# A change to a kernel

A Trainium2 kernel in raw Bass. Each change is traced through the code before it is run; then its result is given, and at the end why.

## The inputs

From the reference program:

~~~python
kernel_name = 'mk_seq_postln_d1_jaxref_r8_d602ba'
_drawn_inputs = setup_inputs
def setup_inputs(seed: int=0):
    np.random.seed(seed)
    _w = jnp.asarray
    def _L0_attn_setup():
        import jax, jax.numpy as jnp
        import numpy as np
        DIM = 128
        N_HEADS = 16
        B, T = (2, 256)
        key = jax.random.key(seed)
        ks = jax.random.split(key, 9)
        s = 1.0 / np.sqrt(DIM)
        return {'x': jax.random.normal(ks[0], (B, T, DIM), dtype=jnp.float32), 'Wq': jax.random.normal(ks[1], (DIM, DIM), dtype=jnp.float32) * s, 'bq': jnp.zeros((DIM,), dtype=jnp.float32), 'Wk': jax.random.normal(ks[2], (DIM, DIM), dtype=jnp.float32) * s, 'bk': jnp.zeros((DIM,), dtype=jnp.float32), 'Wv': jax.random.normal(ks[3], (DIM, DIM), dtype=jnp.float32) * s, 'bv': jnp.zeros((DIM,), dtype=jnp.float32), 'Wo': jax.random.normal(ks[4], (DIM, DIM), dtype=jnp.float32) * s, 'bo': jnp.zeros((DIM,), dtype=jnp.float32)}
    _L0_attn_in = _L0_attn_setup()
    def _L0_ffn_setup():
        import jax, jax.numpy as jnp
        import numpy as np
        B, S, D, E, F = (2, 128, 128, 14, 256)
        key = jax.random.key(seed)
        k0, k1, k2, k3 = jax.random.split(key, 4)
        h = jax.random.normal(k0, (B, S, D), jnp.float32)
        gate_w = jax.random.normal(k1, (E, D), jnp.float32) * 0.02
        w1 = jax.random.normal(k2, (E, D, F), jnp.float32) * (1.0 / np.sqrt(D).astype(np.float32))
        b1 = jnp.zeros((E, F), jnp.float32)
        w2 = jax.random.normal(k3, (E, F, D), jnp.float32) * (1.0 / np.sqrt(F).astype(np.float32))
        b2 = jnp.zeros((E, D), jnp.float32)
        return {'h': h, 'gate_w': gate_w, 'w1': w1, 'b1': b1, 'w2': w2, 'b2': b2}
    _L0_ffn_in = _L0_ffn_setup()
    _d = {'L0_attn_x': _L0_attn_in['x'], 'L0_attn_Wq': _L0_attn_in['Wq'], 'L0_attn_bq': _L0_attn_in['bq'], 'L0_attn_Wk': _L0_attn_in['Wk'], 'L0_attn_bk': _L0_attn_in['bk'], 'L0_attn_Wv': _L0_attn_in['Wv'], 'L0_attn_bv': _L0_attn_in['bv'], 'L0_attn_Wo': _L0_attn_in['Wo'], 'L0_attn_bo': _L0_attn_in['bo'], 'L0_ffn_gate_w': _L0_ffn_in['gate_w'], 'L0_ffn_w1': _L0_ffn_in['w1'], 'L0_ffn_b1': _L0_ffn_in['b1'], 'L0_ffn_w2': _L0_ffn_in['w2'], 'L0_ffn_b2': _L0_ffn_in['b2']}
    _x0 = _d['L0_attn_x']
    _d['L0_attn_x'] = jax.random.normal(jax.random.fold_in(jax.random.key(seed), 1), (8, 512, 128), dtype=_x0.dtype)
    del _x0
    return _d
def setup_inputs(seed=0):
    import zlib
    import numpy as np
    out = dict(_drawn_inputs(seed))
    spreads = {'L0_attn_bq': (0.0, 0.63),
     'L0_attn_bk': (0.0, 0.8),
     'L0_attn_bv': (0.0, 0.1),
     'L0_attn_bo': (0.0, 0.1),
     'L0_ffn_b1': (0.0, 0.348),
     'L0_ffn_b2': (0.0, 0.1)}
    factors = {}
    for name, (base, spread) in spreads.items():
        noise = np.random.default_rng([zlib.crc32(name.encode()), seed]).standard_normal(out[name].shape)
        drawn = base * np.exp(spread * noise) if base else spread * noise
        out[name] = jnp.asarray(drawn.astype(out[name].dtype))
    for name, factor in factors.items():
        out[name] = (out[name] * factor).astype(out[name].dtype)
    return out
~~~

## The kernel

This version passes the check below. Parts that the changes do not touch are left out, as marked.

~~~python
from contextlib import ExitStack
import concourse.bass as bass
from concourse import mybir
ALU = mybir.AluOpType
ACT = mybir.ActivationFunctionType
AX = mybir.AxisListType
F32 = mybir.dt.float32
F32R = mybir.dt.float32r
BF16 = mybir.dt.bfloat16
I32 = mybir.dt.int32
def post_ln_attention_moe(nc, x, xT, WqT, bq, WkT, bk, WvT, bv, WoT, bo, gateT, w1, b1T, w2, b2, out):
    B, T, D = x.shape
    P = 128
    H = 16
    HD = D // H
    NQ = T // P
    NG = H // 4
    E, _, F = w1.shape
    FC = F // P
    NTOK = B * T
    TILES = NTOK // P
    TOPK = 2
    REG = NTOK + P
    ROW = D + 4
    DUMP = E * REG
    STEP = 16
    LAG = 2
    LOOK = 4
    WR = 4
    B1_AT, W2_AT, B2_AT, WCOLS = F, F + FC, 2 * F + FC, 2 * F + FC + D
    FIN = 4
    NT = NTOK * TOPK // P + E - 1
    KNOWN = B - 2
    FULL = 32
    assert FULL <= (KNOWN * T * TOPK - E * (P - 1)) // P
    SCALE = 1.0 / float(D) ** 0.5
    EPS = 1e-5
    NEG = -1e30
    NBANK = 10
    NUNIT = 5
    EB = NQ * E
    with ExitStack() as ctx:
        def sb(name, shape, dt=F32):
            return ctx.enter_context(nc.sbuf_tensor(name, shape, dt))
        def sem(name):
            return ctx.enter_context(nc.semaphore(name))
        dq = nc.dram_tensor("dq", [H, HD, 8, T], BF16).ap()
        dk = nc.dram_tensor("dk", [2, H, HD, 8, T], BF16).ap()
        xs_dram = nc.dram_tensor("xs_dram", [DUMP + P, ROW], F32).ap()
        o_dram = nc.dram_tensor("o_dram", [TOPK * NTOK, D], F32).ap()
# ... lines 51 to 57 left out
        DG = D + E
# ... lines 59 to 79 left out
        TB = T // 32
# ... lines 81 to 90 left out
        vpe = sb("vpe", [P, NQ])
        mhalf = sb("mhalf", [P, NQ])
        moff = sb("moff", [P, NQ])
        x1s = [[sb(f"x1_{parity}_{choice}", [P, NQ, ROW]) for choice in ("first", "second")]
# ... lines 95 to 130 left out
        PICK = 8
        PICKS = ((0, 1, 2), (0, 2), (0, 4), (0,))
        PICK_OF = {("q", 1): (0, 0), ("q", 2): (1, 3), ("q", 3): (3, 4), ("k", 1): (0, 2), ("k", 2): (2, 1), ("k", 3): (3, 0)}
# ... lines 134 to 137 left out
        diag = probs[:].rearrange("p u h t -> p (u h t)")[:, STEP * D:(STEP + B * TOPK * NQ) * D].rearrange(
            "p (q k i w) -> p q k i w", q=B, k=TOPK, i=NQ)
        fin_o = experts[:].rearrange("p e f -> p (e f)")[:, 0:B * NQ * TOPK * D].rearrange(
            "p (u i k d) -> p u i k d", u=B, i=NQ, k=TOPK)
        fin = qst[:].rearrange("p c e t -> p (c e t)").bitcast(F32).rearrange("p (u t) -> p u t", u=FIN)
        fin_st = sb("fin_st", [P, 2, NQ, 6])
        fin_mv = sb("fin_mv", [P, 4, NQ, 2])
        fin_rs = sb("fin_rs", [P, 4, NQ])
        fin_off = sb("fin_off", [P, 4, NQ])
        psum = ctx.enter_context(nc.psum_tensor("psum", [P, 8, T], F32))
        ps_s = psum[:, 0:4, :].rearrange("p (s k) t -> p s k t", s=2)
        ps_t = psum[:, 4:6, :]
        ps_o = psum[:, 6, :]
        ps_m = psum[:, 7, :]
        S = {n: sem(n) for n in """
            const_loaded weights_loaded experts_loaded bias_placed tab_T
            picks_ready picked stacked_act stacked_dve
            idents_ready masks_ready iota_ready const_ready scratch_src scratch_set
            st_zeroed xT_loaded xTv_loaded x_loaded xbo_ready
            q_parts k_parts q_left k_left q_stored k_stored m_high m_split
            m_rows st_filled exp_done s_filled s_reduced masked
            pv_first pv_filled rz_ready o_ready
            gate_loaded wo_loaded bias_means gate_centred w_turned w_turned_out wo_gated gate_folded bv_widened bo_folded lg_copied lg_link
            stats_ready aggr_ready vpe_ready rstd_ready moff_link moff_ready x1_ready x1_ids x1b_ready xr_copied
            top_link hot_ready rank_link pos_ready slot_ready
            gate_exp first_link tab_link free_known tables_ready padded gate_link
            xsT_filled xsT_copied w_copied h_filled gelu_done y_filled y_copied
            diag_ready summed clipped residual_pool residual_dve fin_stats fin_aggr fin_terms fin_rstd fin_off
            fin_ready
            """.split()}
        ITEMS = ("m", "ot", "q", "k", "va", "vb", "on", "woa", "wob", "rk")
        filled = {n: sem(n + "_filled") for n in ITEMS if n not in ("ot", "on")}
        drained = {n: sem(n + "_drained") for n in ITEMS if n not in ("q", "k")}
        xs_loaded = [sem(f"xs_loaded_{r}") for r in range(STEP)]
        scattered = [sem(f"scattered_{parity}") for parity in ("even", "odd")]
        y_scattered = [sem(f"y_scattered_{r}") for r in range(STEP)]
        o_loaded = [sem(f"o_loaded_{q}") for q in range(B)]
        o_loaded_rest = sem("o_loaded_rest")
        out_stored = sem("out_stored")
        qk_loaded = [sem(f"qk_loaded_{c}") for c in range(NG)]
        MISC = {
            (0, 2): "q", (0, 9): "va",
            (1, 1): "vb", (1, 3): "woa", (1, 5): "wob",
            (3, 2): "k", (3, 9): "rk"}
        PART_STEP = 2
        UNIT_AT = {1: 0, 3: 1, 5: 2, 7: 3, 9: 4}
        UNIT_PARTS = ([(0, 3, 0)], [(1, 3, 0)], [(0, 2, 0), (0, 0, 3 * P)], [(1, 2, 0), (1, 0, 3 * P)],
                      [(0, 1, 0), (1, 1, 2 * P)])
        M_AT = 3
        PV_AT = {6: (0,), 9: (1, 3, 2)}
        PV_MASKS = {0: 4, 1: 4, 3: 5, 2: 6}
        OT_AT = 0
        FOLD_AT = {0: 0, 3: 1, 6: 2}
        SHARED_AT = {(1, 4): "woa", (1, 6): "wob", (3, 9): "rk"}
        STATS_AT = {(1, 5): (0, 1), (1, 7): (2, 3)}
        AGGR_AT = (1, 8)
        LOGITS_AT = (2, 2)
        LN_AT = {(2, 6): (0, 1), (2, 8): (2, 3)}
        TOP_AT = {(2, 4): (0,), (2, 6): (1,), (2, 8): (2,), (3, 1): (3,), (3, 2): (4,), (3, 4): (5,), (3, 6): (6,)}
        RANK_AT = {(0, 1): (0,), (0, 3): (1,), (0, 5): (2,)}
        NTOP = 13
        LAST = {
# ... lines 200 to 207 left out
        TABLE_AT = ((2, 6), (3, 2), (3, 6), (3, 7))
        BIAS_AT = (0, 3)
        SCATTER_AT = {(0, 1): (0, 1), (1, 0): (2,), (1, 1): (3,), (2, 0): (4, 5), (2, 1): (6, 7)}
        def live(b):
            return 0 <= b < B
        def closing(b):
            return b == B - 1
        def misc_of(b):
            return LAST["misc"] if closing(b) else MISC
        def ahead(b, c, n):
            return b + (c + n) // NG, (c + n) % NG
        def owner(b, c, item):
            if item == "m":
                bb, cc = ahead(b, c, 1)
                return bb, cc, bb * NG + cc
            bb = b + {"q": 1, "k": 2, "va": 0, "vb": 0}.get(item, -1)
            return bb, None, bb
        ORDER = sorted(MISC)
        def before(b, c, k):
            n = ORDER.index((3, 9) if misc_of(b)[c, k] == "rk" else (c, k))
            bb = b
            for _ in range(3 * len(ORDER)):
                n -= 1
                if n < 0:
                    n, bb = len(ORDER) - 1, bb - 1
                item = MISC[ORDER[n]]
                ob, _, count = owner(bb, ORDER[n][0], item)
                if live(ob):
                    return item, count + 1
            return None
        def batches(body):
            for b in range(-1, B + 1):
                body(b, b % 2)
        def lookup(engine, row, top, j):
            at = j if j < FULL else j - FULL
            _, found = nc.values_load_multi_w_load_instructions(
                tile_ei[j >= FULL][row:row + 1, at:at + LOOK], engines=(engine,), min_val=0, max_val=top,
                skip_runtime_bounds_check_because="the table's entries are clamped as they are made")
            return found
        def y_bank(j):
            return psum[:, 4 + (j % 2 if j < FULL else j % 4), 0:D]
        TAIL = {
            "pe": {(0, 5): (0, 1), (0, 7): (2,), (0, 9): (3,), (1, 0): (4, 5), (1, 4): (6,),
                   (1, 6): (7, 8, 9, 10, 11)},
            "act": {(0, 5): (0, 1, 2, 3), (1, 0): (4, 5), (1, 4): (6, 7, 8), (2, 4): (9, 10), (3, 2): (11,)},
            "dve": {(0, 9): (4,), (1, 1): (5, 6), (1, 5): (7,), (1, 9): (8,), (2, 5): (9,), (2, 9): (10,),
                    (3, 3): (11,), (3, 7): (12,)}}
        DVE_AHEAD = 4
        SPREADS = ((0, 1), (2, 3), (4, 5), (6,), (7,))
        POOL_ADDS = {0: 0, 2: 0, 4: 1}
        TAIL_STEPS = {"pe": 12, "act": 12, "dve": 13}
        TABLE_STEP = 13
        TAKE_STEP = 16
        OUT_AHEAD = 4
        OUT_FIRST = 9
        FIRST_STEPS = 16
        TAB_STEPS = 13
        DIAG_FROM = 14
        def tile_live(j, count=NT):
            return 0 <= j < count
        def seg(g, j):
            h = g % 2
            at = {0: h * T, 1: 2 * T + h * T, 3: 2 * T + h * T + 3 * P, 2: 4 * T + h * 2 * P}[j]
            return at, T - P * j
        def pad_rows(eng, engine, first, end):
            eng.wait_ge(S["free_known"], 1)
            _, rows = nc.values_load_multi_w_load_instructions(
                first_free[0:1, first:end], engines=(engine,), min_val=0, max_val=DUMP,
                skip_runtime_bounds_check_because="a region holds every token and a tile more")
            for row in rows:
                eng.dma_start(xs_dram[bass.ds(row, P), :], pad[:]).then_inc(S["padded"], 16)
        block = ctx.enter_context(nc.Block())
        @block.sync
        def _(sp):
            sp.dma_start(xT_sb[:], xT[0]).then_inc(S["xT_loaded"], 16)
            for dst, src in ((wq_sb, WqT), (wk_sb, WkT), (bq_sb, bq), (bk_sb, bk)):
                sp.dma_start(dst[:], src).then_inc(S["const_loaded"], 16)
            sp.wait_ge(S["scratch_src"], 5)
# ... lines 286 to 288 left out
            def load_weights():
                sp.dma_start(xTv_sb[:], xT[0]).then_inc(S["xTv_loaded"], 16)
                sp.dma_start(wv_sb[:, 0:D], WvT).then_inc(S["weights_loaded"], 16)
            def load_wo():
                for g in range(4):
                    for dst, src in ((wo_sb[32 * g:32 * g + 32, 0:D], WoT), (bv_sb[32 * g:32 * g + 32, :], bv)):
                        sp.dma_start(dst, src.rearrange("(c g d) n -> g c (d n)", c=NG, g=4)[g]
                                     ).then_inc(S["wo_loaded"], 16)
                sp.dma_start(bo_bc[:], bo.to_broadcast([P, D])).then_inc(S["wo_loaded"], 16)
            def load_biases():
                sp.dma_start(b1_sb[:], b1T).then_inc(S["experts_loaded"], 16)
                sp.dma_start(experts[:, :, B2_AT:WCOLS],
                             b2.to_broadcast([P, E * D]).rearrange("p (e d) -> p e d", e=E)
                             ).then_inc(S["experts_loaded"], 16)
            def load_experts(part):
                if part == 0:
                    sp.dma_start(experts[:, :, 0:F], w1.rearrange("e d f -> d e f")).then_inc(S["experts_loaded"], 16)
                else:
                    ch = part - 1
                    sp.dma_start(experts[:, :, W2_AT + P * ch:W2_AT + P * ch + D],
                                 w2.rearrange("e (c p) d -> c p e d", c=FC)[ch]).then_inc(S["experts_loaded"], 16)
# ... lines 310 to 322 left out
            def store_part(b, name, n, odd):
                d = (dq if name == "q" else dk[odd]).rearrange("h d r t -> (h d) r t")
                if name == "q":
                    rows = {1: d[:, 0:3], 2: d[:, 3:6:2], 3: d[:, 4:5]}[n]
                else:
                    rows = {1: d[:, 2:5], 2: d[:, 1:6:4], 3: d[:, 0:1]}[n]
                sp.wait_ge(S[name + "_parts"], 3 * b + n)
                first = 4 * HD if b == 0 else 0
                sp.dma_start(rows[first:P], part[f"{name}_{n}"][first:P, :].unsqueeze(1).to_broadcast(
                    [P - first, rows.shape[1], T])).then_inc(S[name + "_stored"], 16)
            def store_parts(b, name, odd):
                if name == "q" or not (b == 1):
                    for cc in range(NG):
                        taken = b if name == "q" else b - 1
                        if cc == 0:
                            taken = taken - 1
                        if not (taken == 0):
                            sp.wait_ge(qk_loaded[cc], taken * 48)
                for n in (1, 2, 3):
                    store_part(b, name, n, odd)
            def load_tiles(first, end):
                for j in range(first, end):
                    if (j - first) % LOOK == 0:
                        found = lookup(mybir.EngineType.SP, 1, DUMP, j)
                    if j >= STEP:
                        sp.wait_ge(y_scattered[j % STEP], 16 * (j // STEP))
                    sp.dma_start(xs[:, j % STEP, :], xs_dram[bass.ds(found[(j - first) % LOOK], P), :]
                                 ).then_inc(xs_loaded[j % STEP], 16)
# ... lines 351 to 408 left out
            def load_results(q, rows, loaded):
                per = TOPK * len(rows)
                sp.dma_start(fin_o[:, q, rows[0]:rows[-1] + 1, :, :].rearrange("p i k d -> p (i k) d"),
                             o_dram[q * T * TOPK:(q + 1) * T * TOPK, :].rearrange("(p r) d -> p r d", p=P)
                             [:, TOPK * rows[0]:TOPK * rows[0] + per, :]).then_inc(loaded, 16)
            def store_results(q, rows):
                sp.dma_start(out[q].rearrange("(i p) d -> p i d", p=P)[:, rows[0]:rows[-1] + 1, :],
                             xr[:, q * T:(q + 1) * T].rearrange("p (i d) -> p i d", i=NQ)[:, rows[0]:rows[-1] + 1, :]
                             ).then_inc(out_stored, 16)
# ... lines 418 to 431 left out
        def _(pool):
# ... lines 433 to 476 left out
            pool.iota(reg0[:], [[REG, E]], base=0, channel_multiplier=0,
                      allow_small_or_imprecise_dtypes=True).then_inc(S["iota_ready"], 1)
            pool.memset(mhalf[:], -0.5).then_inc(S["iota_ready"], 1)
            def reciprocal_spread(b):
                pool.wait_ge(S["aggr_ready"], NQ * (b + 1))
                pool.tensor_scalar(vpe[:], mv[:, :, 1], EPS, None, ALU.add).then_inc(S["vpe_ready"], 1)
                pool.tensor_scalar(moff[:], mv[:, :, 0], -1.0, None, ALU.mult).then_inc(S["moff_link"], 1)
                pool.wait_ge(S["vpe_ready"], b + 1)
                pool.tensor_tensor(rstd[:], vpe[:], mhalf[:], ALU.pow).then_inc(S["rstd_ready"], 1)
                pool.wait_ge(S["rstd_ready"], b + 1)
                pool.wait_ge(S["moff_link"], b + 1)
                pool.tensor_tensor(moff[:], moff[:], rstd[:], ALU.mult).then_inc(S["moff_ready"], 1)
            def body(b, odd):
                for c in range(NG):
# ... lines 491 to 521 left out
            def add_bias(b):
                pool.wait_ge(S["x_loaded"], 16 * (b + 1))
                if not (b == 0):
                    pool.wait_ge(drained["wob"], b)
                else:
                    pool.wait_ge(S["bo_folded"], 2)
                pool.tensor_tensor(xbo[:], xb[:], bo_bc[:].unsqueeze(1).to_broadcast([P, NQ, D]),
                                   ALU.add).then_inc(S["xbo_ready"], 1)
            def place_ids(b, odd):
                if not (b < 2):
                    pool.wait_ge(scattered[odd], (b - odd) * (NQ * TOPK * 8))
                if not (b == 0):
                    pool.wait_ge(S["slot_ready"], b)
                for k in range(TOPK):
                    pool.tensor_copy(x1s[odd][k][:, :, D:D + 1].bitcast(I32), slot[:, k, :].unsqueeze(2)
                                     ).then_inc(S["x1_ids"], 1)
                pool.wait_ge(S["x1_ids"], TOPK * (b + 1))
                pool.tensor_scalar(slot[:], slot[:], float(T * TOPK), None, ALU.add).then_inc(S["slot_ready"], 1)
            def send_rows(b, c, p, odd):
                at = LAST["scatter"] if closing(b) else SCATTER_AT
                if (c, p) in at and live(b - 2):
                    send(b - 2, odd, at[c, p])
            def send(b, odd, these):
                if 0 in these:
                    pool.wait_ge(S["pos_ready"], b + 1)
                    pool.wait_ge(S["x1_ids"], TOPK * (b + 1))
                    pool.wait_ge(S["x1b_ready"], b + 1)
                for n in these:
                    k, i = n // NQ, n % NQ
                    pool.indirect_dma_start(
                        xs_dram, bass.IndirectOffsetOnAxis(pos[:, odd, k, i:i + 1], 0), x1s[odd][k][:, i, :], None,
                        bounds_check=DUMP - 1).then_inc(scattered[odd], 16)
            def put_out(first, end):
                for j in range(first, end):
                    u = j % STEP
                    pool.wait_ge(S["y_copied"], j + 1)
                    pool.indirect_dma_start(
                        o_dram, bass.IndirectOffsetOnAxis(xs[:, u, D:D + 1].bitcast(I32), 0), y_sb[:, u, :], None,
                        bounds_check=TOPK * NTOK - 1, oob_is_err=False).then_inc(y_scattered[u], 16)
            batches(body)
            put_out(OUT_FIRST, NT)
            pool.wait_ge(S["xr_copied"], 16 * B)
            def add_rows(q):
                pool.wait_ge(S["clipped"], q + 1)
                rows = xr[:, q * T:(q + 1) * T]
                pool.tensor_tensor(rows, rows, fin[:, q % FIN, :], ALU.add).then_inc(S["residual_pool"], 1)
            def spread(n):
                these = SPREADS[n]
                at, count = these[0] % 4, len(these)
                pool.wait_ge(S["fin_aggr"], NQ * (these[-1] + 1))
                if these[0] >= 4:
                    pool.wait_ge(S["fin_ready"], 2 * (these[-1] - 3))
                rs, off, mv_of = (t[:, at:at + count] for t in (fin_rs, fin_off, fin_mv))
                pool.tensor_scalar(rs, mv_of[:, :, :, 1], EPS, None, ALU.add).then_inc(S["fin_terms"], 1)
                pool.tensor_scalar(off, mv_of[:, :, :, 0], -1.0, None, ALU.mult).then_inc(S["fin_terms"], 1)
                pool.wait_ge(S["fin_terms"], 2 * n + 2)
                pool.tensor_tensor(rs, rs, mhalf[:].unsqueeze(1).to_broadcast([P, count, NQ]), ALU.pow
                                   ).then_inc(S["fin_rstd"], 1)
                pool.wait_ge(S["fin_rstd"], n + 1)
                pool.tensor_tensor(off, off, rs, ALU.mult).then_inc(S["fin_off"], 1)
            for n in range(len(SPREADS)):
                for q, ahead_of in POOL_ADDS.items():
                    if ahead_of == n:
                        add_rows(q)
                spread(n)
        @block.scalar
        def _(act):
            def exp_bank(b, c, k):
                n = (b * NG + c) * NBANK + k
                act.wait_ge(S["st_filled"], n + 1)
                if k == 0 and not (b * NG + c < 2):
                    act.wait_ge(S["pv_first"], b * NG + c - 1)
                if k == 2 and not (b * NG + c < 2):
                    act.wait_ge(S["pv_filled"], b * NG + c - 1)
                p, kk = k // 5, k % 5
                act.activation(probs[:, c % 2, p, kk * T:(kk + 1) * T], ps_t[:, k % 2, :], ACT.Exp,
                               scale=SCALE).then_inc(S["exp_done"], 1)
            def take_part(b, name, n, bank):
                if n == 1:
                    act.wait_ge(filled[name], b + 1)
                    if b == 0:
                        act.wait_ge(S["const_loaded"], 64)
                    else:
                        act.wait_ge(S[name + "_stored"], b * 48)
                else:
                    act.wait_ge(S[name + "_left"], 2 * b + n - 1)
                act.activation(part[f"{name}_{n}"][:], bank, ACT.Identity,
                               bias=(bq_sb if name == "q" else bk_sb)[:, 0:1]).then_inc(S[name + "_parts"], 1)
            def keep_values(b, item, odd):
                first = 0 if item == "va" else 2
                halves = ps_m[:, 0:2 * DG].rearrange("p (i w) -> p i w", i=2)
                act.wait_ge(filled[item], b + 1)
                if b == 0:
                    act.wait_ge(S["const_ready"], 4)
                act.activation(vst[:, first:first + 2, :, 0:HD],
                               halves[:, :, 0:D].rearrange("p i (h d) -> p i h d", d=HD), ACT.Copy)
                act.activation(x_lg[:, odd, first:first + 2, :], halves[:, :, D:DG], ACT.Copy
                               ).then_inc(drained[item], 1)
            def layernorm_rows(b, rows, odd):
                if not (b < 2):
                    act.wait_ge(scattered[odd], (b - odd) * (NQ * TOPK * 8))
                    act.wait_ge(S["xr_copied"], 16 * (b - 1))
                act.wait_ge(S["moff_ready"], b + 1)
                for i in rows:
                    act.activation(x1s[odd][0][:, i, 0:D], y[:, i, :], ACT.Identity, bias=moff[:, i:i + 1],
                                   scale=rstd[:, i:i + 1]).then_inc(S["x1_ready"], 1)
            def body(b, odd):
                for c in range(NG):
                    for k in range(NBANK):
                        if k == M_AT + 1 and live(owner(b, c, "m")[0]):
                            _, oc, n = owner(b, c, "m")
                            act.wait_ge(filled["m"], n + 1)
                            if not (n < 2):
                                act.wait_ge(S["m_rows"], 32 * (n - 1))
                            act.activation(nmpart[:, oc % 2, :], ps_o[0:32, 0:P], ACT.Copy).then_inc(drained["m"], 1)
                        if k == M_AT + (1 if b == -1 else 3) and live(owner(b, c, "m")[0]):
                            _, oc, n = owner(b, c, "m")
# ... lines 639 to 650 left out
                        if (c, k) == (LAST["copy"] if closing(b) else (3, 1)) and live(b - 1):
                            act.wait_ge(S["x1_ready"], NQ * b)
                            act.activation(x1s[1 - odd][1][:, :, 0:D], x1s[1 - odd][0][:, :, 0:D], ACT.Copy
                                           ).then_inc(S["x1b_ready"], 1)
                        if b == B and (c, k) == (0, 0):
# ... lines 656 to 671 left out
            for e in range(2):
                act.wait_ge(S["picked"], 1 + e)
                act.activation(kst[0:64, 0, 0, e, :], psum[0:64, 5 + e, :], ACT.Identity, bias=k_ones[0:64, 0:1]
                               ).then_inc(S["stacked_act"], 1)
            act.wait_ge(S["picked"], 4)
            act.activation(qst[:, 0, 1, :], ps_t[:, 0, :], ACT.Copy).then_inc(S["stacked_act"], 1)
            def step(j):
                if tile_live(j):
                    u = j % STEP
                    act.wait_ge(S["xsT_filled"], j + 1)
                    if j >= 2:
                        act.wait_ge(S["h_filled"], j - 1)
                    act.activation(xsT[:, u % 2, :], psum[:, u % 2, 0:P], ACT.Copy).then_inc(S["xsT_copied"], 1)
                j -= 1
                if tile_live(j):
                    u = j % STEP
                    act.wait_ge(S["h_filled"], j + 1)
                    if j >= 2:
                        act.wait_ge(S["y_filled"], j - 1)
                    for ch in range(FC):
                        last = act.activation(hT_sb[:, u % 2, P * ch:P * ch + P], psum[:, 2 + u % 2, P * ch:P * ch + P],
                                              ACT.Gelu, bias=w_cur[:, u % WR, B1_AT + ch:B1_AT + ch + 1])
                    last.then_inc(S["gelu_done"], 1)
            batches(body)
            act.wait_ge(S["top_link"], NTOP * B)
            act.activation(lgm[:], lgm[:], ACT.Exp).then_inc(S["gate_exp"], 1)
            act.activation(dm[:], dm[:], ACT.Exp).then_inc(S["gate_exp"], 1)
            def diagonal(n):
                q, k, i = n // (TOPK * NQ), n // NQ % TOPK, n % NQ
                act.activation(diag[:, q, k, i, :], ident[:], ACT.Copy,
                               scale=gw[:, 4 + k, q * NQ + i:q * NQ + i + 1]).then_inc(S["diag_ready"], 1)
            for j in range(TAIL_STEPS["act"], NT + 1):
                step(j)
                if j == DIAG_FROM:
                    act.wait_ge(S["gate_link"], 8)
                if DIAG_FROM <= j < DIAG_FROM + B * TOPK * NQ:
                    diagonal(j - DIAG_FROM)
            for q in range(B):
                act.wait_ge(S["fin_off"], 1 + [q in these for these in SPREADS].index(True))
                for n in range(NQ):
                    rows = xr[:, q * T + P * n:q * T + P * n + P]
                    last = act.activation(rows, rows, ACT.Identity, bias=fin_off[:, q % 4, n:n + 1],
                                          scale=fin_rs[:, q % 4, n:n + 1])
                    if n % 2:
                        last.then_inc(S["fin_ready"], 1)
        @block.tensor
        def _(pe):
            def score_unit(b, c, u):
                n = (b * NG + c) * NUNIT + u
                if c == 0 and b == 0:
                    if u < 2:
                        pe.wait_ge(S["stacked_act"], 1 + 2 * u)
                        pe.wait_ge(S["stacked_dve"], 2 + u)
                elif u == 0:
                    pe.wait_ge(qk_loaded[c], 48 * (b + 1 if c else b))
                if n == 1:
                    pe.wait_ge(S["gate_centred"], 1)
                if not (n < 2):
                    pe.wait_ge(S["s_reduced"], n - 1)
                for h in range(2):
                    bank = ps_s[:, (c + u) % 2, h, :]
                    for e, i, at in UNIT_PARTS[u]:
                        w = P * (i + 1)
                        pe.matmul(bank[:, at:at + w], qst[:, c, e, P * i:P * i + P], kst[:, c, h, e, 0:w],
                                  start=(at == 0), stop=False, skip_group_check=True)
                    if u < 2:
                        diag_blocks = bank[:, 3 * P:T].rearrange("p (n w) -> p n w", w=P)
                    elif u < 4:
                        diag_blocks = bank[:, 2 * P:T].rearrange("p (n w) -> p n w", w=P)
                    else:
                        diag_blocks = bank.rearrange("p (n w) -> p n w", w=2 * P)[:, :, P:2 * P]
                    pe.matmul(diag_blocks, bident[:], bmask[:, 0:diag_blocks.shape[1], :],
                              start=False, stop=True, skip_group_check=True).then_inc(S["s_filled"], 1)
# ... lines 745 to 759 left out
            def pv(b, c, tiles):
                n = b * NG + c
                pe.wait_ge(S["masked"], 6 * n + max(PV_MASKS[j] for j in tiles))
                if 0 in tiles:
                    pe.wait_ge(drained["vb"], b + 1)
# ... lines 765 to 778 left out
            def turn_maxima(b, c):
                n = b * NG + c
                pe.wait_ge(S["m_split"], n + 1)
                if not (n < 3):
                    pe.wait_ge(drained["ot"], n - 2)
                pe.matmul(ps_o[:, 0:P], nmq[:, c % 2, :], bident[:], start=True,
                          stop=True, skip_group_check=True).then_inc(filled["m"], 1)
            def project(b, name, bank):
                if b == 0:
                    pe.wait_ge(S["const_loaded"], 64)
                pe.wait_ge(S["xT_loaded"], 16 * (b + 1))
                pe.matmul(bank, (wq_sb if name == "q" else wk_sb)[:], xT_sb[:], start=True, stop=True,
                          skip_group_check=True).then_inc(filled[name], 1)
            def take_off(b, name, n, bank):
                if b == 0:
                    pe.wait_ge(S["masks_ready"], 2)
                pe.wait_ge(S[name + "_parts"], 3 * b + n)
                pe.matmul(bank, nident[:], part[f"{name}_{n}"][:], start=False, stop=True, skip_group_check=True
                          ).then_inc(S[name + "_left"], 1)
            def shared(b, c, k, item, odd):
# ... lines 799 to 801 left out
                prev = before(b, c, k)
                if prev is not None and prev[0] in ("q", "k"):
                    pe.wait_ge(S[prev[0] + "_parts"], 3 * prev[1])
                elif prev is not None:
                    pe.wait_ge(drained[prev[0]], prev[1])
                if item in ("q", "k"):
# ... lines 808 to 874 left out
            def turn_table(n):
                if n == 0:
                    pe.wait_ge(drained["rk"], B - 1)
                    pe.wait_ge(S["first_link"], FIRST_STEPS)
                else:
                    pe.wait_ge(drained["rk"], B)
                    pe.wait_ge(S["tab_link"], TAB_STEPS)
                pe.transpose(ps_m[0:2, 0:P], tile_tab[:], ident[:]).then_inc(S["tab_T"], 1)
            def centre_gate():
                pe.wait_ge(S["gate_loaded"], 16)
                pe.wait_ge(S["const_ready"], 1)
                pe.matmul(psum[:, 3, 0:E], mean_w[:], gate_sb[:], start=True, stop=True).then_inc(S["bias_means"], 1)
            def fold(part):
                if part == 0:
# ... lines 889 to 904 left out
            def step(j):
                if tile_live(j):
# ... lines 907 to 910 left out
                    else:
                        pe.wait_ge(S["s_reduced"], NUNIT * NG * B)
                        pe.wait_ge(S["experts_loaded"], 16 * 5)
                    pe.transpose(psum[:, r % 2, 0:P], xs[:, r, 0:D], ident[:]).then_inc(S["xsT_filled"], 1)
                j -= 1
                if tile_live(j):
# ... lines 917 to 921 left out
                    for ch in range(FC):
                        last = pe.matmul(psum[:, 2 + u % 2, P * ch:P * ch + P], w_cur[:, u % WR, P * ch:P * ch + P],
                                         xsT[:, u % 2, :], start=True, stop=True)
                    last.then_inc(S["h_filled"], 1)
# ... lines 926 to 946 left out
            def pick(name, n, e, bank):
                pe.wait_ge(S[name + "_parts"], n)
                which, row = PICK_OF[name, n]
                return pe.matmul(bank, picks[:, which, PICK + P * e - row:PICK + P * e - row + P],
                                 part[f"{name}_{n}"][:], start=(n == 1), stop=(n == 3))
# ... lines 952 to 960 left out
            for e in range(2):
                pick("k", 3, e, psum[:, 5 + e, :]).then_inc(S["picked"], 1)
            pick("q", 3, 0, psum[:, 2, :]).then_inc(S["picked"], 1)
            for n in (1, 2, 3):
                last = pick("q", n, 1, ps_t[:, 0, :])
# ... lines 966 to 974 left out
            for q in range(B):
# ... lines 976 to 980 left out
                for n in range(NQ):
                    pe.matmul(psum[:, q, P * n:P * n + P], ident[:], xr[:, q * T + P * n:q * T + P * n + P],
                              start=(n == 0), stop=False, skip_group_check=True)
            pe.wait_ge(S["diag_ready"], B * TOPK * NQ)
            for q in range(B):
                pe.wait_ge(o_loaded[q], 16)
                for n in range(NQ):
                    if (q, n) == (0, 2):
                        pe.wait_ge(o_loaded_rest, 16)
                    for k in range(TOPK):
                        last = pe.matmul(psum[:, q, P * n:P * n + P], diag[:, q, k, n, :], fin_o[:, q, n, k, :],
                                         start=False, stop=(k == TOPK - 1), skip_group_check=True)
                last.then_inc(S["summed"], 1)
        @block.vector
        def _(dve):
            def linker(s, base):
                n = [0]
                def link(ins):
                    n[0] += 1
                    ins.then_inc(s, 1)
                    dve.wait_ge(s, base + n[0])
                return link
# ... lines 1003 to 1009 left out
            dve.wait_ge(S["scratch_src"], 3)
            dve.tensor_copy(filler[:, 1, :], turned[:, 0:1].to_broadcast([P, 2 * T])).then_inc(S["scratch_src"], 1)
            dve.memset(mean_w[:], 1.0 / D).then_inc(S["const_ready"], 1)
            for h in range(2):
# ... lines 1014 to 1021 left out
            dve.wait_ge(S["bias_means"], 1)
            dve.tensor_tensor(wv_sb[:, D:DG], gate_sb[:], psum[:, 3, 0:E], ALU.subtract).then_inc(S["gate_centred"], 1)
            dve.wait_ge(S["picks_ready"], 2 + sum(len(rows) for rows in PICKS) + 4)
            dve.wait_ge(S["picked"], 1)
            dve.tensor_scalar(kst[64:P, 0, 1, 0, :], psum[64:P, 5, :], k_ones[64:P, 0:1], None, ALU.add
                              ).then_inc(S["stacked_dve"], 1)
            dve.wait_ge(S["picked"], 3)
            dve.tensor_copy(qst[:, 0, 0, :], psum[:, 2, :]).then_inc(S["stacked_dve"], 1)
            dve.wait_ge(S["picked"], 2)
            dve.tensor_scalar(kst[64:P, 0, 1, 1, :], psum[64:P, 6, :], k_ones[64:P, 0:1], None, ALU.add
                              ).then_inc(S["stacked_dve"], 1)
            def fold(part):
                if part == 0:
                    dve.wait_ge(S["wo_loaded"], 16 * 9)
                    dve.tensor_copy(bv_wide[:], bv_sb[:, 0:1].to_broadcast([P, P])).then_inc(S["bv_widened"], 1)
                    dve.wait_ge(S["w_turned"], 1)
                    dve.tensor_copy(turned_w[:].rearrange("p n w -> p (n w)"), ps_m[:, 0:2 * P]
# ... lines 1039 to 1062 left out
            def normalise(b, c):
# ... lines 1064 to 1068 left out
                dve.wait_ge(drained["ot"], n + 1)
                dve.reciprocal(rz[:].unsqueeze(2), ov[:, :, HD:HD + 1]).then_inc(S["rz_ready"], 1)
                dve.wait_ge(S["rz_ready"], n + 1)
                dve.tensor_tensor(o_sb[:, :, HD * c:HD * c + HD], ov[:, :, 0:HD],
                                  rz[:].unsqueeze(2).to_broadcast([P, TB, HD]), ALU.mult).then_inc(S["o_ready"], 1)
                if c == NG - 1:
                    if not (b == 0):
# ... lines 1076 to 1078 left out
            def split_maxima(b, c):
                n = b * NG + c
                if not (n < 2):
                    dve.wait_ge(filled["m"], n - 1)
                dve.wait_ge(S["s_reduced"], NUNIT * (n + 1))
                dve.tensor_copy(nmq[:, c % 2, 0:16], nmax[:, c, :]).then_inc(S["m_high"], 1)
                dve.wait_ge(S["m_high"], n + 1)
                dve.tensor_tensor(nmq[:, c % 2, 16:32], nmax[:, c, :], nmq[:, c % 2, 0:16], ALU.subtract
                                  ).then_inc(S["m_split"], 1)
            def last_bias():
                dve.wait_ge(S["x_loaded"], 16 * B)
                dve.wait_ge(drained["wob"], B - 1)
                dve.tensor_tensor(xbo[:], xb[:], bo_bc[:].unsqueeze(1).to_broadcast([P, NQ, D]),
                                  ALU.add).then_inc(S["xbo_ready"], 1)
            def statistics(b, rows):
                dve.wait_ge(drained["woa" if rows[0] == 0 else "wob"], b + 1)
                for i in rows:
                    dve.bn_stats(st[:, i, :], y[:, i, :]).then_inc(S["stats_ready"], 1)
            def aggregates(b):
                for i in range(NQ):
                    dve.wait_ge(S["stats_ready"], NQ * b + i + 1)
                    dve.bn_aggr(mv[:, i, :], st[:, i, :]).then_inc(S["aggr_ready"], 1)
# ... lines 1101 to 1123 left out
            def logits_offset(b):
                dve.wait_ge(S["lg_link"], 4 * b + 2)
                dve.tensor_tensor(y_lg[:], y_lg[:], bo_lg[:].unsqueeze(1).to_broadcast([P, NQ, E]), ALU.add
                                  ).then_inc(S["lg_link"], 1)
            def logits(b):
                dve.wait_ge(S["lg_link"], 4 * b + 3)
                dve.wait_ge(S["rstd_ready"], b + 1)
                dve.tensor_tensor(lg[:], y_lg[:], bc(rstd[:]), ALU.mult).then_inc(S["lg_link"], 1)
            def bc(a):
                return a.unsqueeze(2).to_broadcast([P, NQ, E])
            def top_wait(b, n):
                dve.wait_ge(S["top_link"], NTOP * b + n)
            def top_part(b, part):
                link = S["top_link"]
                if part in (0, 3):
# ... lines 1139 to 1141 left out
                    else:
                        top_wait(b, n)
                    dve.tensor_reduce(top[:, 2 * k, :], cur[:], AX.X, ALU.max).then_inc(link, 1)
                    top_wait(b, n + 1)
                    dve.tensor_tensor(tmp[:], cur[:], bc(top[:, 2 * k, :]), ALU.is_equal).then_inc(link, 1)
                if part in (1, 4):
                    k, n = (0, 2) if part == 1 else (1, 8)
                    top_wait(b, n)
                    dve.tensor_tensor(tm1[:], tmp[:], rev[:], ALU.mult).then_inc(link, 1)
                    top_wait(b, n + 1)
                    dve.tensor_reduce(top[:, 2 * k + 1, :], tm1[:], AX.X, ALU.max).then_inc(link, 1)
                if part == 2:
                    top_wait(b, 4)
                    dve.tensor_tensor(hot[0][:], rev[:], bc(top[:, 1, :]), ALU.is_equal).then_inc(link, 1)
                    top_wait(b, 5)
                    dve.scalar_tensor_tensor(out=lg2[:], in0=hot[0][:], scalar=-3e38, in1=lg[:], op0=ALU.mult,
                                             op1=ALU.add).then_inc(link, 1)
                if part == 5:
# ... lines 1160 to 1168 left out
            def counts():
                return dve.tensor_tensor(tabs[:, 0, :], nxt[:], reg0[:], ALU.subtract)
            def tiles(table, last_part):
                rows_of, tiles_of = tabs[:, 0, :], tabs[:, 1, :]
                table(dve.tensor_scalar(rows_of, rows_of, 1.0 / P, last_part - 0.5 + 1.0 / 512, ALU.mult, ALU.add))
                table(dve.tensor_copy(tabs_i[:], rows_of))
                table(dve.tensor_copy(tiles_of, tabs_i[:]))
            def entries(table):
                passed, moved, upto, step_to = (tabs[:, n, :] for n in range(4))
                table(dve.tensor_scalar(passed, upto, tile_no[:, 0:1], None, ALU.is_le))
                table(dve.tensor_tensor(moved, passed, step_to, ALU.mult))
                table(dve.tensor_reduce(tile_tab[:], tabs[:, 0:2, :], AX.X, ALU.add))
            def clamps(table):
                table(dve.tensor_scalar(tile_tab[:, 0:1], tile_tab[:, 0:1], float(E - 1), float(WCOLS), ALU.min,
                                        ALU.mult))
                table(dve.tensor_scalar(tile_tab[:, 1:2], tile_tab[:, 1:2], float(DUMP), None, ALU.min))
            def first_table(part):
                tiles_of, upto, step_to = (tabs[:, n, :] for n in range(1, 4))
# ... lines 1187 to 1191 left out
                elif part == 1:
                    dve.wait_ge(S["first_link"], 2)
                    table = linker(S["first_link"], 2)
                    tiles(table, 0.0)
                    table(dve.tensor_tensor_scan(upto, unit[:], tiles_of, 0.0, ALU.mult, ALU.add))
                    table(dve.tensor_scalar(step_to, tiles_of, -float(P), float(REG), ALU.mult, ALU.add))
                    table(dve.tensor_tensor(region[:], upto, tiles_of, ALU.subtract))
                    table(dve.tensor_scalar(region[:], region[:], -1.0, float(FULL), ALU.mult, ALU.add))
                    table(dve.scalar_tensor_tensor(out=done[:, 0:E], in0=region[:], scalar=0.0, in1=tiles_of,
                                                   op0=ALU.max, op1=ALU.min))
                    entries(table)
                    table(dve.scalar_tensor_tensor(out=tile_tab[:, 1:2], in0=tile_no[:], scalar=float(P),
                                                   in1=tile_tab[:, 1:2], op0=ALU.mult, op1=ALU.add))
                    clamps(table)
                else:
                    table = linker(S["first_link"], FIRST_STEPS)
                    table(dve.memset(done[:, E:E + 1], 0.0))
                    table(dve.tensor_tensor(region[:], done[:, 1:E + 1], done[:, 0:E], ALU.subtract))
                    table(dve.tensor_scalar(region[:], region[:], float(P), float(REG), ALU.mult, ALU.add))
                    table(dve.tensor_tensor(rest[:], tile_no[:], done[:, 0:1], ALU.add))
            def second_table():
# ... lines 1213 to 1218 left out
                table(dve.tensor_tensor(tiles_of, tiles_of, done[:, 0:E], ALU.subtract))
                table(dve.tensor_tensor_scan(upto, unit[:], tiles_of, 0.0, ALU.mult, ALU.add))
                table(dve.scalar_tensor_tensor(out=step_to, in0=tiles_of, scalar=-float(P), in1=region[:],
                                               op0=ALU.mult, op1=ALU.add))
                entries(table)
                table(dve.scalar_tensor_tensor(out=tile_tab[:, 1:2], in0=rest[:], scalar=float(P),
                                               in1=tile_tab[:, 1:2], op0=ALU.mult, op1=ALU.add))
                clamps(table)
            def take_table(n):
                dve.wait_ge(S["tab_T"], n + 1)
                dve.tensor_copy(tile_ei[n][:], ps_m[0:2, 0:P]).then_inc(S["tables_ready"], 1)
                dve.wait_ge(S["tables_ready"], n + 1)
# ... lines 1231 to 1250 left out
            def gates():
                dve.wait_ge(S["gate_exp"], 2)
                gate = linker(S["gate_link"], 0)
                g = lambda n: gw[:, n, :]
                gate(dve.tensor_reduce(g(0), lgm[:].rearrange("p (t e) -> p t e", e=E), AX.X, ALU.add))
                gate(dve.reciprocal(g(1), g(0)))
                gate(dve.tensor_tensor(g(2), dm[:], g(1), ALU.mult))
                gate(dve.tensor_tensor(g(0), g(1), g(2), ALU.add))
                gate(dve.tensor_scalar(g(0), g(0), 1e-10, None, ALU.max))
                gate(dve.reciprocal(g(3), g(0)))
                gate(dve.tensor_tensor(g(4), g(1), g(3), ALU.mult))
                gate(dve.tensor_tensor(g(5), g(2), g(3), ALU.mult))
            def rank_part(b, part, odd):
                link = S["rank_link"]
                if part == 0:
                    for k, t in ((0, tmp), (1, tm1)):
                        dve.tensor_tensor(t[:], hot[k][:], rank[:], ALU.mult).then_inc(link, 1)
                if part == 1:
                    for k, t in ((0, tmp), (1, tm1)):
# ... lines 1270 to 1314 left out
                        if closing(b) and (c, k) == TABLE_AT[0]:
                            first_table(0)
                        if closing(b) and (c, k) in LAST["rank"]:
                            for n in LAST["rank"][c, k]:
                                rank_part(b - 1, n, 1 - odd)
                        if closing(b) and (c, k) == TABLE_AT[1]:
                            first_table(1)
                        if closing(b) and (c, k) == TABLE_AT[3]:
                            take_table(0)
                            first_table(2)
                            for j in range(DVE_AHEAD):
                                step(j)
                        if (c, k) == (3, 9) and b == B:
                            for n in range(3):
                                rank_part(b - 1, n, 1 - odd)
            batches(body)
            second_table()
            for j in range(TAIL_STEPS["dve"], NT + WR):
                if j == TAKE_STEP:
                    take_table(1)
                step(j)
                if j == TABLE_STEP:
                    gates()
            dve.wait_ge(S["xr_copied"], 16 * B)
            for q in range(B + 1):
                if q < B:
                    rows = xr[:, q * T:(q + 1) * T]
                    dve.wait_ge(S["summed"], q + 1)
                    dve.tensor_scalar(fin[:, q % FIN, :], psum[:, q, :], 100.0, -100.0, ALU.min, ALU.max).then_inc(S["clipped"], 1)
                g = q - 1
                if g >= 0:
                    if g in POOL_ADDS:
                        dve.wait_ge(S["residual_pool"], 1 + sum(p < g for p in POOL_ADDS))
                    else:
                        dve.wait_ge(S["residual_dve"], g + 1 - sum(p < g for p in POOL_ADDS))
                    if g >= 2:
                        dve.wait_ge(S["fin_aggr"], NQ * (g - 1))
                    for n in range(NQ):
                        dve.bn_stats(fin_st[:, g % 2, n, :], xr[:, g * T + P * n:g * T + P * n + P]).then_inc(S["fin_stats"], 1)
                    if g >= 4:
                        dve.wait_ge(S["fin_off"], 1 + [g - 4 in these for these in SPREADS].index(True))
                    for n in range(NQ):
                        dve.wait_ge(S["fin_stats"], NQ * g + n + 1)
                        dve.bn_aggr(fin_mv[:, g % 4, n, :], fin_st[:, g % 2, n, :]).then_inc(S["fin_aggr"], 1)
                if q < B and q not in POOL_ADDS:
                    dve.wait_ge(S["clipped"], q + 1)
                    dve.tensor_tensor(rows, rows, fin[:, q % FIN, :], ALU.add).then_inc(S["residual_dve"], 1)
_NAMES = ['x', 'xT', 'WqT', 'bq', 'WkT', 'bk', 'WvT', 'bv', 'WoT', 'bo', 'gateT', 'w1', 'b1T', 'w2', 'b2']
def kernel(**inputs):
    import numpy as _np
    import concourse.bacc as _bacc
    from concourse import mybir as _mybir
    from concourse.bass_utils import run_bass_kernel_spmd as _run
    a = {k: _np.asarray(v) for k, v in inputs.items()}
    laid = {
        'x': a['L0_attn_x'], 'xT': a['L0_attn_x'].transpose(0, 2, 1),
# ... lines 1371 to 1380 left out
    for name in _NAMES:
        v = _np.ascontiguousarray(laid[name])
        arrays[f"in_{name}"] = v
        args.append(nc.dram_tensor(f"in_{name}", v.shape, _mybir.dt.from_np(v.dtype), kind="ExternalInput").ap())
    out = nc.dram_tensor("out", laid['x'].shape, F32, kind="ExternalOutput").ap()
# ... lines 1386 to 1389 left out
~~~

## The check

Each version is built for the chip and then run in the instruction-level simulator with its race detector on. The run must end, and the outputs must be finite and agree with the reference within bounds. A version can fail by a data race, a semaphore race, a deadlock, NaN or inf, wrong values, a read of memory that it has not written, or a refusal by the build. The simulator fills memory that was never written with NaN and refuses most reads of bytes that still belong to an earlier tile.

## Change 1, to the kernel above

~~~diff
--- before.py
+++ after.py
@@ -253,7 +253,7 @@
             "dve": {(0, 9): (4,), (1, 1): (5, 6), (1, 5): (7,), (1, 9): (8,), (2, 5): (9,), (2, 9): (10,),
                     (3, 3): (11,), (3, 7): (12,)}}
         DVE_AHEAD = 4
-        SPREADS = ((0, 1), (2, 3), (4, 5), (6,), (7,))
+        SPREADS = ((0,), (1, 2), (3, 4), (5,), (6,), (7,))
         POOL_ADDS = {0: 0, 2: 0, 4: 1}
         TAIL_STEPS = {"pe": 12, "act": 12, "dve": 13}
         TABLE_STEP = 13
@@ -572,13 +572,10 @@
                 if these[0] >= 4:
                     pool.wait_ge(S["fin_ready"], 2 * (these[-1] - 3))
                 rs, off, mv_of = (t[:, at:at + count] for t in (fin_rs, fin_off, fin_mv))
-                pool.tensor_scalar(rs, mv_of[:, :, :, 1], EPS, None, ALU.add).then_inc(S["fin_terms"], 1)
-                pool.tensor_scalar(off, mv_of[:, :, :, 0], -1.0, None, ALU.mult).then_inc(S["fin_terms"], 1)
-                pool.wait_ge(S["fin_terms"], 2 * n + 2)
-                pool.tensor_tensor(rs, rs, mhalf[:].unsqueeze(1).to_broadcast([P, count, NQ]), ALU.pow
-                                   ).then_inc(S["fin_rstd"], 1)
+                pool.tensor_scalar(rs, mv_of[:, :, :, 1], EPS, -0.5, ALU.add, ALU.pow).then_inc(S["fin_rstd"], 1)
                 pool.wait_ge(S["fin_rstd"], n + 1)
-                pool.tensor_tensor(off, off, rs, ALU.mult).then_inc(S["fin_off"], 1)
+                pool.scalar_tensor_tensor(out=off, in0=mv_of[:, :, :, 0], scalar=-1.0, in1=rs, op0=ALU.mult,
+                                          op1=ALU.mult).then_inc(S["fin_off"], 1)
             for n in range(len(SPREADS)):
                 for q, ahead_of in POOL_ADDS.items():
                     if ahead_of == n:
~~~

### Trace

1. Inventory.
 - Hunk 1: `SPREADS` goes from five groups to six, `((0,), (1, 2), (3, 4), (5,), (6,), (7,))`. It drives `spread`, the `fin_off` thresholds on Scalar and Vector, and the slots `these[0] % 4` of `fin_mv`, `fin_rs` and `fin_off`.
 - Hunk 2: in `spread`, two tensor_scalar ops, a wait on `fin_terms` and a pow against `mhalf` become one `tensor_scalar(... ALU.add, ALU.pow)` that increments `fin_rstd`. The final product becomes a `scalar_tensor_tensor` that reads `fin_mv` again and increments `fin_off`.

2. Do the semaphore counts still match? `fin_rstd` rises once per group, and `wait_ge(S["fin_rstd"], n + 1)` asks for 1 through 6. `fin_off` also ends at 6. `fin_terms` has neither increment nor wait left in `spread`. Scalar asks `1 + index` of the group: q=0 needs 1, q=1,2 need 2, q=3,4 need 3, q=5 needs 4, q=6 needs 5, q=7 needs 6. Every value is reached.

3. Does the new grouping deadlock? Pool runs `add_rows(0)`, `add_rows(2)`, spread 0, `add_rows(4)`, spread 1, then the rest. Here `add_rows(4)` needs `clipped` 5. Vector clips q=4 before the statistics of g=3, and no earlier trip waits on `fin_off`, so 5 arrives. At g=4 Vector needs `residual_pool` 3 and `fin_off` 1, both available. At g=5 and g=6 it needs `fin_off` 2, and spread 1 needs only `fin_aggr` 12. At g=7 it needs `fin_off` 3, and spread 2 needs `fin_aggr` 20, complete after g=4. Spread 3 needs `fin_aggr` 24 and `fin_ready` 4, which Scalar gives after q=1. Spreads 4 and 5 need `fin_ready` 6 and 8, given after q=2 and q=3. No cycle appears.

4. Is the fused arithmetic equal? Before: (var + EPS) raised to `mhalf`, which is -0.5. Now: add EPS, then pow -0.5 as an immediate. The offset is (mean * -1) * rs, the old product. `rs` is written by Pool and read by the next Pool instruction after the `fin_rstd` wait. The mean is now read later, so could Vector overwrite it? The first overwrite of slot 0 is g=4, behind `fin_off` 1. That increment sits on the instruction making the last read. Slots 1 and 2 wait for 2, and slot 3 waits for 3. The fusion closes.

5. Are the operands legal? All three tensors are in SBUF, fp32, on 128 partitions, so the Trainium skill's ban on GpSimd touching PSUM is not met. The Trainium skill does not say whether this engine takes `scalar_tensor_tensor`; no printed line refuses it.

6. Do the slot slices fit? `fin_rs` and `fin_off` are `[P, 4, NQ]` and `fin_mv` is `[P, 4, NQ, 2]`, with NQ = 4. The line is `t[:, at:at + count]`.
 - n=0, (0,): 0:1.
 - n=1, (1, 2): 1:3.
 - n=2, (3, 4): at = 3, count = 2, slice 3:5 on a dimension of 4.
 - n=3, 4, 5: 1:2, 2:3, 3:4.
 The old pairs began at 0, 2 and 0 and never crossed the end. Group (3, 4) would need slots 3 and 0, which no contiguous slice gives.

7. What does 3:5 yield? If indexing is NumPy-like here too, the slice is cut to 3:4. Could shapes then disagree? The old pow used `to_broadcast([P, count, NQ])`, with count 2, but that line is removed. In the new code all operands come from the same cut slice, shape [P, 1, 4], so they agree. A builder that checks slice bounds strictly would instead refuse here; that behaviour is not settled by a printed line.

8. Following the cut slice: spread 2 writes `fin_rs[:, 3]` and `fin_off[:, 3]`, serving q=3. Nothing computes q=4 from the new `fin_mv[:, 0]`. Later groups write slots 1, 2 and 3, so slot 0 keeps batch 0's numbers.

9. Scalar at q=4 waits for `fin_off` 3 and reads `fin_off[:, q % 4, n:n+1]` and `fin_rs[:, q % 4, n:n+1]`, slot 0. Those bytes were written by spread 0 and are ordered, so there is neither a race nor NaN. Batch 4's 512 rows are scaled and shifted by batch 0's mean and deviation. The inputs are random per batch, so row variances and means differ, and the final layernorm is finite but off throughout out[4].

10. Is the missing `fin_ready` wait for n=2 (`these[0]` is 3) also a race? With the cut slice, slot 3 gets its first write, so no earlier reader exists. It adds nothing.

11. Weighing: semaphores and fusion hold, while the slot wrap of (3, 4) is certain on every schedule. With NumPy-like slicing the forecast is wrong values in batch 4; a bounds refusal at build is the main alternative.

Verdict before the run: it gives wrong values (chance of passing: 3 in 100).

### Result

The version was refused by the build.

~~~text
AssertionError: tensor_scalar on nc.gpsimd: op0=add and op1=pow must each be one of bypass, add, subtract, mult, max, min, is_equal, is_gt, is_ge, is_le, is_lt, the Pool engine's TENSOR_SCALAR op set (neuron-cc: NCC_IXCG966 "Instruction engine check failed (Pool)"; a bit-vector op pair is a Vector-engine-only form there, NCC_IBIR766). not_equal and the bit-vector ops run on nc.vector.tensor_scalar; divide, pow, mod and abs_max on neither engine's tensor_scalar
  line 1383, in kernel: post_ln_attention_moe(nc, *args, out)
  line 431, in post_ln_attention_moe: @block.gpsimd
  line 583, in _: spread(n)
  line 575, in spread: pool.tensor_scalar(rs, mv_of[:, :, :, 1], EPS, -0.5, ALU.add, ALU.pow).then_inc(S["fin_rstd"], 1)
~~~

## Why change 1 failed

Another version passed the same check. Against the failing version (the hunks that bear on the fault; 4 others are left out):

~~~diff
--- before.py
+++ after.py
@@ -253,8 +253,10 @@
             "dve": {(0, 9): (4,), (1, 1): (5, 6), (1, 5): (7,), (1, 9): (8,), (2, 5): (9,), (2, 9): (10,),
                     (3, 3): (11,), (3, 7): (12,)}}
         DVE_AHEAD = 4
-        SPREADS = ((0,), (1, 2), (3, 4), (5,), (6,), (7,))
+        SPREADS = ((0, 1), (2, 3), (4,), (5,), (6,), (7,))
         POOL_ADDS = {0: 0, 2: 0, 4: 1}
+        LAST_ACT = ("take", 0), ("take", 1), ("take", 2), ("take", 3), ("take", 4), ("scale", 0), ("scale", 1), \
+            ("take", 5), ("take", 6), ("scale", 2), ("take", 7), *(("scale", q) for q in range(3, B))
         TAIL_STEPS = {"pe": 12, "act": 12, "dve": 13}
         TABLE_STEP = 13
         TAKE_STEP = 16
@@ -572,10 +574,13 @@
                 if these[0] >= 4:
                     pool.wait_ge(S["fin_ready"], 2 * (these[-1] - 3))
                 rs, off, mv_of = (t[:, at:at + count] for t in (fin_rs, fin_off, fin_mv))
-                pool.tensor_scalar(rs, mv_of[:, :, :, 1], EPS, -0.5, ALU.add, ALU.pow).then_inc(S["fin_rstd"], 1)
+                pool.tensor_scalar(rs, mv_of[:, :, :, 1], EPS, None, ALU.add).then_inc(S["fin_terms"], 1)
+                pool.tensor_scalar(off, mv_of[:, :, :, 0], -1.0, None, ALU.mult).then_inc(S["fin_terms"], 1)
+                pool.wait_ge(S["fin_terms"], 2 * n + 2)
+                pool.tensor_tensor(rs, rs, mhalf[:].unsqueeze(1).to_broadcast([P, count, NQ]), ALU.pow
+                                   ).then_inc(S["fin_rstd"], 1)
                 pool.wait_ge(S["fin_rstd"], n + 1)
-                pool.scalar_tensor_tensor(out=off, in0=mv_of[:, :, :, 0], scalar=-1.0, in1=rs, op0=ALU.mult,
-                                          op1=ALU.mult).then_inc(S["fin_off"], 1)
+                pool.tensor_tensor(off, off, rs, ALU.mult).then_inc(S["fin_off"], 1)
             for n in range(len(SPREADS)):
                 for q, ahead_of in POOL_ADDS.items():
                     if ahead_of == n:
~~~

The build refuses `pool.tensor_scalar(rs, mv_of[:, :, :, 1], EPS, -0.5, ALU.add, ALU.pow)`. The rule comes from the message: on `nc.gpsimd`, both ops of a `tensor_scalar` must belong to a listed Pool set of bypass, add, subtract, mult, max, min and comparisons. `ALU.add` is in it; `ALU.pow` is not, and the message says pow runs on neither engine's `tensor_scalar`. The assertion fires while the program is traced, in `spread(n)`. The first call is n = 0, so the grouping plays no part in this refusal.

The kernel before the change kept the add in a `tensor_scalar` and did the power as `pool.tensor_tensor(rs, rs, mhalf[:]..., ALU.pow)`, a form that built and passed. The same split stands in `reciprocal_spread`. The repair restores it: the `EPS` add with `None` as second scalar and no second op, the `fin_terms` increments, the wait for `2 * n + 2`, then the power through `mhalf`. That removes the refused instruction and is a cure. The repair also replaces the `scalar_tensor_tensor` on `pool`. Whether the build would have refused that one is not run, because it stopped earlier. The skill pages print no Pool op set, so the message alone decides.

On a chip. The build refuses this version, so no program exists and nothing reaches a chip.

The trace in hindsight. Step 5 went wrong. It looked at memory space, dtype and partitions, then at `scalar_tensor_tensor`, and never asked whether `ALU.pow` is legal as the second op of `pool.tensor_scalar`. It also closed `scalar_tensor_tensor` on "no printed line refuses it", which is the absence of a rule. Step 4 assumed that equal arithmetic makes an equal instruction. Step 11 carried this on: it said that the fusion holds and forecast wrong values, with a slice bounds refusal as the main alternative, but the build refused the fused instruction itself.

The printed code gave a warning: `pool.memset(mhalf[:], -0.5)` fills a tensor with a constant, and both places that need the power use it through `tensor_tensor`, although an immediate would be shorter. That was a reason to suspect the op, though not proof.

The counts in steps 2 and 3 recount correctly. Steps 6 to 9 found a separate fault: group `(3, 4)` gives the slice 3:5 on a dimension of 4. Its effect is not run, and the cut to 3:4 was an assumption. The passing version lacks it, since `((0, 1), (2, 3), (4,), (5,), (6,), (7,))` gives slices that end at 4 or below.

To carry over. When a change fuses Pool instructions into one `tensor_scalar` with two ops, check each op against the set the Pool engine accepts for that instruction; `pow` accepted in a `tensor_tensor` does not show that it is accepted there.
